# A change to a kernel

A Trainium2 kernel in Tile for eight cores. Each change is traced through the code before it is run; then its result is given, and at the end why.

## The inputs

From the reference program:

~~~python
kernel_name = 'mk_seq_preln_d2_jaxref_r8_7c1e3d'
~~~

The reference program's inputs, by name, type and shape, before any split over the cores:

~~~text
L0_attn_x: bfloat16 [8, 512, 256]
L0_attn_Wq: bfloat16 [256, 256]
L0_attn_Wk: bfloat16 [256, 64]
L0_attn_Wv: bfloat16 [256, 64]
L0_attn_Wo: bfloat16 [256, 256]
L0_ffn_router_w: bfloat16 [32, 256]
L0_ffn_w_gate: bfloat16 [32, 256, 96]
L0_ffn_w_up: bfloat16 [32, 256, 96]
L0_ffn_w_down: bfloat16 [32, 96, 256]
L1_attn_w_qkv: bfloat16 [256, 768]
L1_attn_b_qkv: bfloat16 [768]
L1_attn_w_out: bfloat16 [256, 256]
L1_attn_b_out: bfloat16 [256]
L1_ffn_gate_w: bfloat16 [16, 256]
L1_ffn_w1: bfloat16 [16, 176, 256]
L1_ffn_w2: bfloat16 [16, 256, 176]
L1_ffn_w3: bfloat16 [16, 176, 256]
L1_ffn_sw1: bfloat16 [352, 256]
L1_ffn_sw2: bfloat16 [256, 352]
L1_ffn_sw3: bfloat16 [352, 256]
~~~

## The kernel

This version passes the check below.

~~~python
import numpy as np
import ml_dtypes
import concourse.bass as bass
import concourse.tile as tile
from concourse import mybir
F32 = mybir.dt.float32
BF = mybir.dt.bfloat16
U32 = mybir.dt.uint32
ALU = mybir.AluOpType
AF = mybir.ActivationFunctionType
AX = mybir.AxisListType
PSUM = bass.MemoryType.PSUM
EPS = 1e-5
def input_shard_spec():
    return {"L0_attn_x": (("core_a", "core_b", "hbm"), None, None)}
def _tables():
    t = np.arange(512, dtype=np.float64)[:, None]
    inv = 1.0 / 10000.0 ** (np.arange(8, dtype=np.float64) / 8)
    ang = t * inv
    cos = np.concatenate([np.cos(ang), np.cos(ang)], 1)
    sin = np.concatenate([-np.sin(ang), np.sin(ang)], 1)
    tab = np.stack([cos, sin], 1).reshape(4, 128, 32).transpose(1, 0, 2).reshape(128, 128)
    iota = np.tile(np.arange(16), (128, 1))
    f = np.concatenate([tab, iota, np.full((128, 1), -0.5)], 1).astype(np.float32)
    b = np.eye(128).astype(ml_dtypes.bfloat16)
    return f, b
class K:
    def __init__(self, tc, ins, outs):
        self.tc, self.nc, self.ins, self.outs = tc, tc.nc, ins, outs
    def load(self, P):
        nc, ins = self.nc, self.ins
        f, b = _tables()
        fd = nc.inline_tensor(f, name="ftab")
        bd = nc.inline_tensor(b, name="btab")
        D = nc.sync.dma_start
        x0 = P.tile([128, 4, 256], BF, name="x0")
        xs = ins["L0_attn_x"][0].rearrange("(t p) d -> p t d", p=128)
        D(out=x0[:, 0:2, :], in_=xs[:, 0:2])
        ft = P.tile([128, 145], F32, name="ft")
        D(out=ft[:], in_=fd[:])
        idn = P.tile([128, 128], BF, name="idn")
        D(out=idn[:], in_=bd[:])
        wqkv0 = P.tile([128, 2, 384], BF, name="wqkv0")
        kt = lambda a: a.rearrange("(k p) n -> p k n", p=128)
        D(out=wqkv0[:, :, 0:256], in_=kt(ins["L0_attn_Wq"][:]))
        D(out=wqkv0[:, :, 256:320], in_=kt(ins["L0_attn_Wk"][:]))
        D(out=wqkv0[:, :, 320:384], in_=kt(ins["L0_attn_Wv"][:]))
        D(out=x0[:, 2:4, :], in_=xs[:, 2:4])
        wo0 = P.tile([128, 2, 256], BF, name="wo0")
        D(out=wo0[:], in_=kt(ins["L0_attn_Wo"][:]))
        rw = P.tile([32, 256], BF, name="rw")
        D(out=rw[:], in_=ins["L0_ffn_router_w"][:])
        gw = P.tile([16, 256], BF, name="gw")
        D(out=gw[:], in_=ins["L1_ffn_gate_w"][:])
        wg = P.tile([128, 2, 32, 96], BF, name="wg")
        wu = P.tile([128, 2, 32, 96], BF, name="wu")
        wd = P.tile([128, 2, 12, 256], BF, name="wd")
        wdd = ins["L0_ffn_w_down"][:].rearrange("e i d -> (e i) d").rearrange("(g p t) d -> p g t d", g=2, p=128)
        for g in range(2):
            es = slice(g * 16, g * 16 + 16)
            for w, nm in ((wg, "L0_ffn_w_gate"), (wu, "L0_ffn_w_up")):
                for k in range(2):
                    D(out=w[:, k, es, :], in_=ins[nm][es].rearrange("e (k p) i -> p k e i", p=128)[:, k])
            D(out=wd[:, g], in_=wdd[:, g])
        wqkv1 = P.tile([128, 2, 768], BF, name="wqkv1")
        D(out=wqkv1[:], in_=kt(ins["L1_attn_w_qkv"][:]))
        wo1 = P.tile([128, 2, 256], BF, name="wo1")
        D(out=wo1[:], in_=kt(ins["L1_attn_w_out"][:]))
        bias1 = P.tile([1, 1024], BF, name="bias1")
        D(out=bias1[:, 0:768], in_=ins["L1_attn_b_qkv"][:].unsqueeze(0))
        D(out=bias1[:, 768:1024], in_=ins["L1_attn_b_out"][:].unsqueeze(0))
        w1n, w3n = (P.tile([128, 2, 2816], BF, name=n) for n in ("w1t", "w3t"))
        w2n = P.tile([128, 2, 16, 176], BF, name="w2n")
        s1n, s3n = (P.tile([128, 2, 352], BF, name=n) for n in ("s1t", "s3t"))
        s2n = P.tile([128, 2, 352], BF, name="s2n")
        w1d, w3d = (ins[n][:].rearrange("e i d -> (e i) d") for n in ("L1_ffn_w1", "L1_ffn_w3"))
        for k in range(2):
            ks = slice(k * 128, k * 128 + 128)
            nc.sync.dma_start_transpose(out=w1n[:, k, :], in_=w1d[:, ks])
            nc.sync.dma_start_transpose(out=w3n[:, k, :], in_=w3d[:, ks])
            nc.sync.dma_start_transpose(out=s1n[:, k, :], in_=ins["L1_ffn_sw1"][:, ks])
            nc.sync.dma_start_transpose(out=s3n[:, k, :], in_=ins["L1_ffn_sw3"][:, ks])
        for k in range(2):
            ks = slice(k * 128, k * 128 + 128)
            D(out=w2n[:, k], in_=ins["L1_ffn_w2"][:, ks, :].rearrange("e p i -> p e i"))
            D(out=s2n[:, k, :], in_=ins["L1_ffn_sw2"][ks, :])
        self.__dict__.update({k: v for k, v in locals().items() if k not in ("self", "nc", "ins")})
        ones = P.tile([1, 128], BF, name="ones")
        nc.vector.memset(ones[:], 1.0)
        self.ones = ones
        self.kpad = [P.tile([128, 512], BF, name=f"kpad{i}") for i in range(4)]
        for t in self.kpad:
            nc.gpsimd.memset(t[:], 0.0)
        self.va = [P.tile([128, 4, 4, 17], BF, name="va0"), P.tile([128, 4, 16, 17], BF, name="va1")]
        for t in self.va:
            nc.gpsimd.memset(t[:, :, :, 16:17], 1.0)
        self.QT = P.tile([128, 2, 512], BF, name="QT")
        self.KT = P.tile([128, 4, 512], BF, name="KT")
        self.rl = P.tile([128, 2, 2, 2, 16], F32, name="rl")
        self.rwT = P.tile([128, 2, 32], BF, name="rwT")
        self.gwT = P.tile([128, 2, 16], BF, name="gwT")
        self.w2t = P.tile([128, 22, 256], BF, name="w2t")
        self.s2t = P.tile([128, 3, 256], BF, name="s2t")
    def mt(self, shape, dtype=F32):
        return self.pm.tile(shape, dtype, name="m", tag="m")
    def prep(self):
        nc = self.nc
        m = self.mt([128, 2, 64], BF)
        for k in range(2):
            nc.tensor.transpose(m[:, k, 0:32], self.rw[:, k * 128 : k * 128 + 128], self.idn[:32, :32])
            nc.tensor.transpose(m[:, k, 32:48], self.gw[:, k * 128 : k * 128 + 128], self.idn[:16, :16])
        nc.vector.tensor_copy(self.rwT[:], m[:, :, 0:32])
        nc.vector.tensor_copy(self.gwT[:], m[:, :, 32:48])
    def prep_w2(self, n, n_of):
        nc = self.nc
        w2f = self.w2n[:].rearrange("p k e i -> p k (e i)")
        ts = list(range(22))[n * 22 // n_of : (n + 1) * 22 // n_of]
        for a in range(0, len(ts), 4):
            tt = ts[a : a + 4]
            m = self.mt([128, 4, 256], BF)
            for j, t in enumerate(tt):
                for k in range(2):
                    nc.tensor.transpose(m[:, j, k * 128 : k * 128 + 128], w2f[:, k, t : t + 127 * 22 + 1 : 22], self.idn[:])
            nc.vector.tensor_copy(self.w2t[:, tt[0] : tt[0] + len(tt), :], m[:, : len(tt), :])
        if n == n_of - 1:
            m = self.mt([128, 3, 256], BF)
            for j, c in enumerate((128, 128, 96)):
                for k in range(2):
                    nc.tensor.transpose(m[:c, j, k * 128 : k * 128 + 128], self.s2n[:, k, j * 128 : j * 128 + c], self.idn[:])
            nc.vector.tensor_copy(self.s2t[:, 0:2, :], m[:, 0:2, :])
            nc.vector.tensor_copy(self.s2t[:96, 2, :], m[:96, 2, :])
    def lnT(self, src, dst):
        nc, W = self.nc, self.W
        st = W.tile([128, 6], F32, name="st")
        nc.vector.bn_stats(st[:], src)
        mv = W.tile([128, 2], F32, name="mv")
        nc.vector.bn_aggr(mv[:], st[:])
        ve = W.tile([128, 1], F32, name="ve")
        nc.vector.tensor_scalar(ve[:], mv[:, 1:2], EPS, None, op0=ALU.add)
        rs = W.tile([128, 1], F32, name="rs")
        nc.gpsimd.tensor_tensor(rs[:], ve[:], self.ft[:, 144:145], op=ALU.pow)
        xn = W.tile([128, 256], BF, name="xn")
        nc.vector.tensor_scalar(xn[:], src, mv[:, 0:1], rs[:], op0=ALU.subtract, op1=ALU.mult)
        m = self.mt([128, 2, 128], BF)
        for k in range(2):
            nc.tensor.transpose(m[:, k, :], xn[:, k * 128 : k * 128 + 128], self.idn[:])
        nc.scalar.copy(dst, m[:])
    def proj(self, l, i):
        nc, W = self.nc, self.W
        ts = slice(i * 128, i * 128 + 128)
        xT = W.tile([128, 2, 128], BF, name="xT")
        self.lnT(self.x0[:, i, :] if l == 0 else self.xr[i][:], xT[:])
        qb = W.tile([128, 256], BF, name="qb")
        kp = self.kpad[i]
        kpo = kp[:].rearrange("p (v g c) -> p v g c", v=2, g=8)
        if l == 0:
            m = self.mt([128, 384])
            for k in range(2):
                nc.tensor.matmul(m[:], xT[:, k, :], self.wqkv0[:, k, :], start=(k == 0), stop=(k == 1))
            nc.scalar.copy(self.va[0][:, i, :, 0:16], m[:, 320:384].rearrange("p (h d) -> p h d", d=16))
            cs = self.ft[:, i * 32 : i * 32 + 32].rearrange("p (a j d) -> p a j d", a=2, j=2)
            v = m[:, 0:320].rearrange("p (h j d) -> p h j d", j=2, d=8)
            bc = lambda a: cs[:, a].unsqueeze(1).to_broadcast([128, 20, 2, 8])
            t1 = W.tile([128, 20, 2, 8], F32, name="t1")
            t2 = W.tile([128, 20, 2, 8], F32, name="t2")
            nc.vector.tensor_tensor(t1[:], v, bc(0), op=ALU.mult)
            nc.vector.tensor_tensor(t2[:], v[:, :, ::-1, :], bc(1), op=ALU.mult)
            f1 = t1[:].rearrange("p h j d -> p (h j d)")
            f2 = t2[:].rearrange("p h j d -> p (h j d)")
            nc.vector.tensor_tensor(qb[:], f1[:, 0:256], f2[:, 0:256], op=ALU.add)
            kk = lambda f: f[:, 256:320].rearrange("p (h d) -> p h d", d=16).unsqueeze(2).to_broadcast([128, 4, 2, 16])
            for vv in range(2):
                o = kpo[:, vv].rearrange("p (h u) c -> p h u c", u=2)[:, :, :, vv * 16 : vv * 16 + 16]
                nc.gpsimd.tensor_tensor(o, kk(f1), kk(f2), op=ALU.add)
        else:
            m = self.mt([128, 512])
            for k in range(2):
                nc.tensor.matmul(m[:], xT[:, k, :], self.wqkv1[:, k, 0:512], start=(k == 0), stop=False)
            nc.tensor.matmul(m[:], self.ones[:], self.bias1[:, 0:512], start=False, stop=True)
            nc.scalar.copy(qb[:], m[:, 0:256])
            ki = m[:, 256:512].rearrange("p (g v d) -> p v g d", v=2, d=16)
            for vv in range(2):
                nc.vector.tensor_copy(kpo[:, vv, :, vv * 16 : vv * 16 + 16], ki[:, vv])
            m = self.mt([128, 256])
            for k in range(2):
                nc.tensor.matmul(m[:], xT[:, k, :], self.wqkv1[:, k, 512:768], start=(k == 0), stop=False)
            nc.tensor.matmul(m[:], self.ones[:], self.bias1[:, 512:768], start=False, stop=True)
            nc.scalar.copy(self.va[1][:, i, :, 0:16], m[:].rearrange("p (h d) -> p h d", d=16))
        m = self.mt([128, 6, 128], BF)
        for a in range(2):
            nc.tensor.transpose(m[:, a, :], qb[:, a * 128 : a * 128 + 128], self.idn[:])
        for a in range(4):
            nc.tensor.transpose(m[:, 2 + a, :], kp[:, a * 128 : a * 128 + 128], self.idn[:])
        nc.vector.tensor_copy(self.QT[:, :, ts], m[:, 0:2, :])
        nc.vector.tensor_copy(self.KT[:, :, ts], m[:, 2:6, :])
    def attn(self, l, half):
        nc, W = self.nc, self.W
        qt = [0, 1] if half == 0 else [2, 3]
        q0 = qt[0] * 128
        ysb = [W.tile([128, 256], BF, name=f"ysb{a}") for a in range(2)]
        for T in range(2):
            o = self.po.tile([128, 2, 8, 17], F32, name="o")
            for hl in range(8):
                r, v = hl // 2, hl % 2
                rs = slice(32 * r, 32 * r + 32)
                kv = (2 * T + r // 2) if l == 0 else 8 * T + hl
                pts = []
                for st in range(half + 1):
                    s = self.ps.tile([128, 512], F32, name="s")
                    diag = st == half
                    n = 384 if diag else 512
                    for jj in range(2):
                        j = 2 * st + jj
                        if diag and jj == 1:
                            os, qs = slice(256, 384), slice(q0 + 128, q0 + 256)
                        else:
                            os, qs = slice(jj * 256, jj * 256 + 256), slice(q0, q0 + 256)
                        nc.tensor.matmul(s[:, os], self.KT[rs, 2 * v + T, j * 128 : j * 128 + 128], self.QT[rs, T, qs], start=True, stop=True)
                    p = W.tile([128, 512], BF, name="pT", bufs=6)
                    nc.scalar.activation(p[:, :n], s[:, :n], AF.Exp, scale=0.25)
                    if diag:
                        pd = p[:].rearrange("p (a b) -> p a b", a=2)[:, :, 0:128]
                        nc.gpsimd.affine_select(out=pd, in_=pd, pattern=[[0, 2], [1, 128]], compare_op=ALU.is_ge, fill=0.0, base=0, channel_multiplier=-1)
                    pts.append(p)
                for a in range(2):
                    q = qt[a]
                    for j in range(q + 1):
                        c = (j % 2) * 256 + (a * 128 if not (j == 2 * half + 1) else 0)
                        nc.tensor.matmul(o[:, a, hl, :], pts[j // 2][:, c : c + 128], self.va[l][:, j, kv, :], start=(j == 0), stop=(j == q))
            rl = self.rl[:, l, half, T, :].rearrange("p (a h) -> p a h", a=2)
            nc.vector.reciprocal(rl, o[:, :, :, 16])
            for a in range(2):
                nc.vector.tensor_tensor(
                    ysb[a][:, T * 128 : T * 128 + 128].rearrange("p (h d) -> p h d", d=16),
                    o[:, a, :, 0:16], rl[:, a, :].unsqueeze(2).to_broadcast([128, 8, 16]), op=ALU.mult)
        for a in range(2):
            i = qt[a]
            m = self.mt([128, 2, 128], BF)
            for k in range(2):
                nc.tensor.transpose(m[:, k, :], ysb[a][:, k * 128 : k * 128 + 128], self.idn[:])
            yT = W.tile([128, 2, 128], BF, name="yT")
            nc.scalar.copy(yT[:], m[:])
            m = self.mt([128, 256])
            wo = self.wo0 if l == 0 else self.wo1
            for k in range(2):
                nc.tensor.matmul(m[:], yT[:, k, :], wo[:, k, :], start=(k == 0), stop=(k == 1 and l == 0))
            if l == 1:
                nc.tensor.matmul(m[:], self.ones[:], self.bias1[:, 768:1024], start=False, stop=True)
            xn = self.X.tile([128, 256], F32, name=f"xr{i}", bufs=4)
            nc.vector.tensor_tensor(xn[:], m[:], self.x0[:, i, :] if l == 0 else self.xr[i][:], op=ALU.add)
            self.xr[i] = xn
    def route(self, l, xT):
        nc, W = self.nc, self.W
        E = 32 if l == 0 else 16
        rT = self.rwT if l == 0 else self.gwT
        m = self.mt([128, E])
        for k in range(2):
            nc.tensor.matmul(m[:], xT[:, k, :], rT[:, k, :], start=(k == 0), stop=(k == 1))
        lg = W.tile([128, E], F32, name="lg")
        nc.vector.tensor_copy(lg[:], m[:])
        m8 = W.tile([128, 8], F32, name="m8")
        nc.vector.max(m8[:], lg[:])
        nm = W.tile([128, 1], F32, name="nm")
        nc.vector.tensor_scalar(nm[:], m8[:, 0:1], -1.0, None, op0=ALU.mult)
        ex = W.tile([128, E], F32, name="ex")
        sm = W.tile([128, 2], F32, name="sm")
        we = W.tile([128, E], F32, name="we")
        if l == 0:
            nc.scalar.activation(ex[:], lg[:], AF.Exp, bias=nm[:])
            mr = W.tile([128, E], F32, name="mr")
            nc.vector.match_replace(out=mr[:], in_to_replace=m8[:], in_values=lg[:], imm_value=-3e38)
            nc.vector.scalar_tensor_tensor(we[:], mr[:], -2e38, ex[:], op0=ALU.is_le, op1=ALU.mult, accum_out=sm[:, 0:1])
        else:
            nc.scalar.activation(ex[:], lg[:], AF.Exp, bias=nm[:], accum_out=sm[:, 0:1])
            ix = W.tile([128, 8], U32, name="ix")
            nc.vector.max_index(ix[:], m8[:], lg[:])
            ixf = W.tile([128, 2], F32, name="ixf")
            nc.vector.tensor_copy(ixf[:], ix[:, 0:2])
            mk = W.tile([128, E], F32, name="mk")
            nc.vector.tensor_scalar(mk[:], self.ft[:, 128:144], ixf[:, 0:1], None, op0=ALU.is_equal)
            nc.vector.scalar_tensor_tensor(mk[:], self.ft[:, 128:144], ixf[:, 1:2], mk[:], op0=ALU.is_equal, op1=ALU.add)
            nc.vector.tensor_tensor(we[:], ex[:], mk[:], op=ALU.mult)
        nc.vector.reciprocal(sm[:, 1:2], sm[:, 0:1])
        G = 2 if l == 0 else 1
        R = 8
        we2 = W.tile([128, 2, 16, 8], BF, name="we2")
        src = we[:].rearrange("p (g e) -> p g e", g=G).unsqueeze(3).to_broadcast([128, G, 16, R])
        nc.vector.tensor_scalar(we2[:, :G], src, sm[:, 1:2], 0.5, op0=ALU.mult, op1=ALU.mult)
        return we2, G
    def ffn(self, l, half):
        nc, W = self.nc, self.W
        qt = [0, 1] if half == 0 else [2, 3]
        xT = W.tile([128, 2, 256], BF, name="xTf")
        wb = [W.tile([128, 256], BF, name=f"wb{g}") for g in range(2 - l)]
        for a in range(2):
            cs = slice(a * 128, a * 128 + 128)
            self.lnT(self.xr[qt[a]][:], xT[:, :, cs])
            we2, G = self.route(l, xT[:, :, cs])
            m = self.mt([128, G, 128])
            for g in range(G):
                nc.tensor.matmul(m[:, g, :], we2[:, g].rearrange("p e r -> p (e r)"), self.idn[:], start=True, stop=True)
            for g in range(G):
                nc.scalar.copy(wb[g][:, cs], m[:, g, :])
        steps = []
        if l == 0:
            for g in range(2):
                fg = [w[:, :, g * 16 : g * 16 + 16, :].rearrange("p k e i -> p k (e i)") for w in (self.wg, self.wu)]
                for t in range(0, 12, 2):
                    steps.append(([(fg[0][:, :, t + d : t + d + 127 * 12 + 1 : 12], fg[1][:, :, t + d : t + d + 127 * 12 + 1 : 12], self.wd[:, g, t + d, :], 128) for d in range(2)], wb[g]))
        else:
            sh = [(self.s1n[:, :, c * 128 : c * 128 + n], self.s3n[:, :, c * 128 : c * 128 + n], self.s2t[:n, c, :], n) for c, n in ((0, 128), (1, 128), (2, 96))]
            steps.append((sh[0:2], None))
            steps.append((sh[2:3], None))
            for t in range(0, 22, 2):
                steps.append(([(self.w1n[:, :, t + d : t + d + 127 * 22 + 1 : 22], self.w3n[:, :, t + d : t + d + 127 * 22 + 1 : 22], self.w2t[:, t + d, :], 128) for d in range(2)], wb[0]))
        y = self.py.tile([128, 2, 256], F32, name="y")
        first = True
        for si, (tl, w) in enumerate(steps):
            P = tl[0][3]
            n = len(tl)
            g = self.pg.tile([128, 2, 256], F32, name="g", tag="g")
            u = self.pg.tile([128, 2, 256], F32, name="u", tag="g")
            for d, (a, b, c, pp) in enumerate(tl):
                for k in range(2):
                    nc.tensor.matmul(g[:pp, d, :], a[:, k, :], xT[:, k, :], start=(k == 0), stop=(k == 1))
                for k in range(2):
                    nc.tensor.matmul(u[:pp, d, :], b[:, k, :], xT[:, k, :], start=(k == 0), stop=(k == 1))
            th = W.tile([128, 2, 256], BF, name="th", bufs=3)
            nc.scalar.activation(th[:P, :n], g[:P, :n], AF.Tanh, scale=0.5)
            uw = W.tile([128, 2, 256], BF, name="uw", bufs=3)
            if w is not None:
                nc.vector.tensor_tensor(uw[:], u[:], w[:].unsqueeze(1).to_broadcast([128, 2, 256]), op=ALU.mult)
            else:
                nc.vector.tensor_scalar(uw[:P, :n], u[:P, :n], 0.5, None, op0=ALU.mult)
            gg = W.tile([128, 2, 256], BF, name="gg", bufs=3)
            nc.vector.scalar_tensor_tensor(gg[:P, :n], th[:P, :n], 1.0, g[:P, :n], op0=ALU.add, op1=ALU.mult)
            h = W.tile([128, 2, 256], BF, name="h", bufs=4)
            nc.gpsimd.tensor_tensor(h[:P, :n], gg[:P, :n], uw[:P, :n], op=ALU.mult)
            last = si == len(steps) - 1
            for d, (a, b, c, pp) in enumerate(tl):
                for q in range(2):
                    nc.tensor.matmul(y[:, q, :], h[:pp, d, q * 128 : q * 128 + 128], c, start=first, stop=(last and d == n - 1), skip_group_check=True)
                    first = False
        for a in range(2):
            i = qt[a]
            if l == 0:
                xn = self.X.tile([128, 256], F32, name=f"xr{i}", bufs=4)
                nc.vector.tensor_tensor(xn[:], y[:, a, :], self.xr[i][:], op=ALU.add)
                self.xr[i] = xn
            else:
                nc.vector.tensor_tensor(self.xo[:, i, :], y[:, a, :], self.xr[i][:], op=ALU.add)
def kernel(tc, ins, outs):
    nc = tc.nc
    s = K(tc, ins, outs)
    with tc.sbuf_pool(name="P", bufs=1) as P:
        s.load(P)
        s.xo = P.tile([128, 4, 256], BF, name="xo")
        every = P.tile([128, 8, 1024], BF, name="every")
        with tc.sbuf_pool(name="W", bufs=2) as s.W, tc.sbuf_pool(name="X", bufs=4) as s.X, \
             tc.psum_pool(name="pg", bufs=3) as s.pg, tc.psum_pool(name="py", bufs=1) as s.py, \
             tc.psum_pool(name="ps", bufs=2) as s.ps, tc.psum_pool(name="po", bufs=1) as s.po, \
             tc.psum_pool(name="pm", bufs=1) as s.pm:
            s.xr = [None] * 4
            for i in range(4):
                s.proj(0, i)
            s.attn(0, 0)
            s.prep()
            s.ffn(0, 0)
            s.attn(0, 1)
            s.ffn(0, 1)
            s.proj(1, 0)
            s.proj(1, 1)
            s.attn(1, 0)
            s.prep_w2(0, 1)
            s.ffn(1, 0)
            s.proj(1, 2)
            s.proj(1, 3)
            s.attn(1, 1)
            s.ffn(1, 1)
        with tc.collective(replica_groups=[list(range(8))], shared_outs=[every[:]], sems=1) as cc:
            (recv,) = cc.sems
            inc = cc.remote_dma_broadcast_einops(every[:], s.xo[:].rearrange("p t d -> p (t d)"), remote_sem=recv, repeat="R p f -> S p R f")
            cc.wait_inc(recv, 16, acquire=[every[:]])
        ov = outs[0].rearrange("r (t p) d -> p r t d", p=128)
        for r in range(8):
            nc.sync.dma_start(out=ov[:, r], in_=every[:, r, :].rearrange("p (t d) -> p t d", t=4))
~~~

## The check

Each version is built for the chip and then run in the instruction-level simulator with its race detector on. The run must end, and the outputs must be finite and agree with the reference within bounds. A version can fail by a data race, a semaphore race, a deadlock, NaN or inf, wrong values, a read of memory that it has not written, or a refusal by the build. The simulator fills memory that was never written with NaN and refuses most reads of bytes that still belong to an earlier tile. Tile gives a tile its slot at its first write; tiles of one tag take their slots in the order in which the code first writes them, while other ready work may be reordered; a deadlock over slots is found when the kernel is built.

## Change 1, to the kernel above

~~~diff
--- before.py
+++ after.py
@@ -102,8 +102,13 @@
         self.w2t = P.tile([128, 22, 256], BF, name="w2t")
         self.s2t = P.tile([128, 3, 256], BF, name="s2t")
     def mt(self, shape, dtype=F32):
-        return self.pm.tile(shape, dtype, name="m", tag="m")
+        if self.sfx == "f":
+            return self.pg.tile(shape, dtype, name="mf", tag="g")
+        return self.ps.tile(shape, dtype, name="m", tag="s")
+    def wt(self, shape, dtype, name):
+        return self.W.tile(shape, dtype, name=name + self.sfx)
     def prep(self):
+        self.sfx = "a"
         nc = self.nc
         m = self.mt([128, 2, 64], BF)
         for k in range(2):
@@ -111,41 +116,41 @@
             nc.tensor.transpose(m[:, k, 32:48], self.gw[:, k * 128 : k * 128 + 128], self.idn[:16, :16])
         nc.vector.tensor_copy(self.rwT[:], m[:, :, 0:32])
         nc.vector.tensor_copy(self.gwT[:], m[:, :, 32:48])
-    def prep_w2(self, n, n_of):
+    def prep_w2(self, c):
         nc = self.nc
         w2f = self.w2n[:].rearrange("p k e i -> p k (e i)")
-        ts = list(range(22))[n * 22 // n_of : (n + 1) * 22 // n_of]
-        for a in range(0, len(ts), 4):
-            tt = ts[a : a + 4]
+        tt = list(range(22))[4 * c : 4 * c + 4]
+        if tt:
             m = self.mt([128, 4, 256], BF)
             for j, t in enumerate(tt):
                 for k in range(2):
                     nc.tensor.transpose(m[:, j, k * 128 : k * 128 + 128], w2f[:, k, t : t + 127 * 22 + 1 : 22], self.idn[:])
             nc.vector.tensor_copy(self.w2t[:, tt[0] : tt[0] + len(tt), :], m[:, : len(tt), :])
-        if n == n_of - 1:
+        else:
             m = self.mt([128, 3, 256], BF)
-            for j, c in enumerate((128, 128, 96)):
+            for j, n in enumerate((128, 128, 96)):
                 for k in range(2):
-                    nc.tensor.transpose(m[:c, j, k * 128 : k * 128 + 128], self.s2n[:, k, j * 128 : j * 128 + c], self.idn[:])
+                    nc.tensor.transpose(m[:n, j, k * 128 : k * 128 + 128], self.s2n[:, k, j * 128 : j * 128 + n], self.idn[:])
             nc.vector.tensor_copy(self.s2t[:, 0:2, :], m[:, 0:2, :])
             nc.vector.tensor_copy(self.s2t[:96, 2, :], m[:96, 2, :])
     def lnT(self, src, dst):
-        nc, W = self.nc, self.W
-        st = W.tile([128, 6], F32, name="st")
+        nc = self.nc
+        st = self.wt([128, 6], F32, "st")
         nc.vector.bn_stats(st[:], src)
-        mv = W.tile([128, 2], F32, name="mv")
+        mv = self.wt([128, 2], F32, "mv")
         nc.vector.bn_aggr(mv[:], st[:])
-        ve = W.tile([128, 1], F32, name="ve")
+        ve = self.wt([128, 1], F32, "ve")
         nc.vector.tensor_scalar(ve[:], mv[:, 1:2], EPS, None, op0=ALU.add)
-        rs = W.tile([128, 1], F32, name="rs")
+        rs = self.wt([128, 1], F32, "rs")
         nc.gpsimd.tensor_tensor(rs[:], ve[:], self.ft[:, 144:145], op=ALU.pow)
-        xn = W.tile([128, 256], BF, name="xn")
+        xn = self.wt([128, 256], BF, "xn")
         nc.vector.tensor_scalar(xn[:], src, mv[:, 0:1], rs[:], op0=ALU.subtract, op1=ALU.mult)
         m = self.mt([128, 2, 128], BF)
         for k in range(2):
             nc.tensor.transpose(m[:, k, :], xn[:, k * 128 : k * 128 + 128], self.idn[:])
         nc.scalar.copy(dst, m[:])
     def proj(self, l, i):
+        self.sfx = "a"
         nc, W = self.nc, self.W
         ts = slice(i * 128, i * 128 + 128)
         xT = W.tile([128, 2, 128], BF, name="xT")
@@ -194,19 +199,20 @@
         nc.vector.tensor_copy(self.QT[:, :, ts], m[:, 0:2, :])
         nc.vector.tensor_copy(self.KT[:, :, ts], m[:, 2:6, :])
     def attn(self, l, half):
+        self.sfx = "a"
         nc, W = self.nc, self.W
         qt = [0, 1] if half == 0 else [2, 3]
         q0 = qt[0] * 128
         ysb = [W.tile([128, 256], BF, name=f"ysb{a}") for a in range(2)]
         for T in range(2):
             o = self.po.tile([128, 2, 8, 17], F32, name="o")
-            for hl in range(8):
+            for hl in (0, 2, 4, 6, 1, 3, 5, 7):
                 r, v = hl // 2, hl % 2
                 rs = slice(32 * r, 32 * r + 32)
                 kv = (2 * T + r // 2) if l == 0 else 8 * T + hl
                 pts = []
                 for st in range(half + 1):
-                    s = self.ps.tile([128, 512], F32, name="s")
+                    s = self.ps.tile([128, 512], F32, name="s", tag="s")
                     diag = st == half
                     n = 384 if diag else 512
                     for jj in range(2):
@@ -216,7 +222,7 @@
                         else:
                             os, qs = slice(jj * 256, jj * 256 + 256), slice(q0, q0 + 256)
                         nc.tensor.matmul(s[:, os], self.KT[rs, 2 * v + T, j * 128 : j * 128 + 128], self.QT[rs, T, qs], start=True, stop=True)
-                    p = W.tile([128, 512], BF, name="pT", bufs=6)
+                    p = W.tile([128, 512], BF, name="pT", bufs=8)
                     nc.scalar.activation(p[:, :n], s[:, :n], AF.Exp, scale=0.25)
                     if diag:
                         pd = p[:].rearrange("p (a b) -> p a b", a=2)[:, :, 0:128]
@@ -287,7 +293,8 @@
         src = we[:].rearrange("p (g e) -> p g e", g=G).unsqueeze(3).to_broadcast([128, G, 16, R])
         nc.vector.tensor_scalar(we2[:, :G], src, sm[:, 1:2], 0.5, op0=ALU.mult, op1=ALU.mult)
         return we2, G
-    def ffn(self, l, half):
+    def dispatch(self, l, half):
+        self.sfx = "a"
         nc, W = self.nc, self.W
         qt = [0, 1] if half == 0 else [2, 3]
         xT = W.tile([128, 2, 256], BF, name="xTf")
@@ -301,6 +308,13 @@
                 nc.tensor.matmul(m[:, g, :], we2[:, g].rearrange("p e r -> p (e r)"), self.idn[:], start=True, stop=True)
             for g in range(G):
                 nc.scalar.copy(wb[g][:, cs], m[:, g, :])
+        return xT, wb
+    def ffn(self, l, half, disp, inter=()):
+        self.sfx = "f"
+        inter = list(inter)
+        nc, W = self.nc, self.W
+        qt = [0, 1] if half == 0 else [2, 3]
+        xT, wb = disp
         steps = []
         if l == 0:
             for g in range(2):
@@ -336,6 +350,8 @@
             nc.vector.scalar_tensor_tensor(gg[:P, :n], th[:P, :n], 1.0, g[:P, :n], op0=ALU.add, op1=ALU.mult)
             h = W.tile([128, 2, 256], BF, name="h", bufs=4)
             nc.gpsimd.tensor_tensor(h[:P, :n], gg[:P, :n], uw[:P, :n], op=ALU.mult)
+            if inter and si % 2:
+                inter.pop(0)()
             last = si == len(steps) - 1
             for d, (a, b, c, pp) in enumerate(tl):
                 for q in range(2):
@@ -358,25 +374,29 @@
         every = P.tile([128, 8, 1024], BF, name="every")
         with tc.sbuf_pool(name="W", bufs=2) as s.W, tc.sbuf_pool(name="X", bufs=4) as s.X, \
              tc.psum_pool(name="pg", bufs=3) as s.pg, tc.psum_pool(name="py", bufs=1) as s.py, \
-             tc.psum_pool(name="ps", bufs=2) as s.ps, tc.psum_pool(name="po", bufs=1) as s.po, \
-             tc.psum_pool(name="pm", bufs=1) as s.pm:
+             tc.psum_pool(name="ps", bufs=3) as s.ps, tc.psum_pool(name="po", bufs=1) as s.po:
             s.xr = [None] * 4
-            for i in range(4):
-                s.proj(0, i)
+            s.prep()
+            s.proj(0, 0)
+            s.proj(0, 1)
             s.attn(0, 0)
-            s.prep()
-            s.ffn(0, 0)
+            d0a = s.dispatch(0, 0)
+            s.proj(0, 2)
+            s.proj(0, 3)
             s.attn(0, 1)
-            s.ffn(0, 1)
+            d0b = s.dispatch(0, 1)
+            s.ffn(0, 0, d0a)
             s.proj(1, 0)
             s.proj(1, 1)
             s.attn(1, 0)
-            s.prep_w2(0, 1)
-            s.ffn(1, 0)
+            d1a = s.dispatch(1, 0)
+            s.ffn(0, 1, d0b, [lambda c=c: s.prep_w2(c) for c in (6, 0, 1, 2, 3, 4, 5)])
             s.proj(1, 2)
             s.proj(1, 3)
             s.attn(1, 1)
-            s.ffn(1, 1)
+            d1b = s.dispatch(1, 1)
+            s.ffn(1, 0, d1a)
+            s.ffn(1, 1, d1b)
         with tc.collective(replica_groups=[list(range(8))], shared_outs=[every[:]], sems=1) as cc:
             (recv,) = cc.sems
             inc = cc.remote_dma_broadcast_einops(every[:], s.xo[:].rearrange("p t d -> p (t d)"), remote_sem=recv, repeat="R p f -> S p R f")
~~~

### Trace

1. The diff, hunk by hunk.
   - `mt` drops the `pm` pool. It takes tag "s" of `ps`, or tag "g" of `pg` when `self.sfx == "f"`. `wt` adds a suffix to W names.
   - `prep` sets `sfx` to "a".
   - `prep_w2(c)` handles four columns of `w2t` per call, or `s2t` when its list is empty.
   - `lnT` takes its small tiles through `wt`.
   - `proj` and `attn` set `sfx`. `attn` reorders `hl`, tags `s` as "s" and gives `pT` 8 slots.
   - `ffn` is split into `dispatch` (`xTf`, `wb`) and `ffn(l, half, disp, inter)`. `ffn` pops one callable at odd `si`.
   - `kernel` has `ps` at 3, no `pm`, and a new call order.

2. PSUM banks. Before: pg 3 + py 1 + ps 2 + po 1 + pm 1 = 8. After: 3 + 1 + 3 + 1 = 8. The largest `mt` shapes are [128,512] F32 and [128,4,256] BF, each 2048 bytes, which is one bank. The Trainium skill's PSUM page gives eight banks of 2 KiB, so the space fits.

3. Is `sfx` set before `mt` first reads it? `s.prep()` is now the first call after `load`, and its first line is `self.sfx = "a"`. `load` calls no `mt`. `lnT` runs only from `proj` and `dispatch`, both "a", so the names are `sta`, `mva`, `vea`, `rsa` and `xna`, all distinct. Closed.

4. Can tag "s" deadlock? In `proj(0,0)` the tiles are the `lnT` m, the 384-column m and the six-block m. Each is read out before the next is required. In `attn(0,1)` two `s` tiles per head are freed by their `Exp`. `pT` holds two per head in 8 slots, freed by the head's own matmuls into `o`. The second `o` waits only for the reciprocal and multiplies of the first. No tile waits on a later one, so no cycle.

5. Does the new `hl` order break accumulation in `o`? For each (a, hl) the loop `for j in range(q + 1)` runs with `start=(j == 0)`, as a complete group before the next. A start clears the bits of the bank, but groups already finished keep their data. Head columns 17·hl are unaffected by order. Heads 0, 2, 4, 6 use row slices 0, 32, 64, 96, each into its own `s` tile; reuse of a slot waits for the `Exp`, which follows the earlier matmul. `kv` is computed from `hl` itself. Closed.

6. Do the dispatch tiles live long enough? `xTf`, `wb0` and `wb1` have 2 slots. `d0a` and `d0b` fill both. `dispatch(1,0)` reuses `d0a`'s slot after `ffn(0,0)` has been written in the code. `dispatch(1,1)` reuses `d0b`'s slot after `ffn(0,1)`. For `wb1` there are only two tiles. Closed.

7. Is `xr` right at each read? `dispatch(0,0)` follows `attn(0,0)`, and `attn(0,1)` touches only `xr[2]`, `xr[3]`. `ffn(0,0)` updates `xr[0:2]` before `proj(1,0)`. `ffn(0,1)` updates `xr[2:4]` before `proj(1,2)`. `proj(1,0)` overwrites KT and QT columns 0 to 255 only after their readers in `attn(0,0)` and `attn(0,1)` in code order, and Tile orders the overlap. `attn(1,0)` reads j = 0 and 1 only. Values agree.

8. Does the interleaved `mf` tile harm tag "g"? In step `si` the order is `g`, `u`, tanh, `uw`, `gg`, `h`, then the callable. Every reader of `g` and `u` is already written, and `mf` takes the third slot and is freed by its copy. `y` is in another bank, so transposes there do not clear its bits. Closed.

9. Who writes each column of `w2t`, and how many callables run? The list is `(6, 0, 1, 2, 3, 4, 5)`, seven entries. The condition is `if inter and si % 2`. For l = 0 the steps are 2 values of g times `range(0, 12, 2)`, six each, so 12 steps, si 0 to 11.
   - si = 1 pops c = 6: `range(22)[24:28]` is empty, so `s2t` is written.
   - si = 3 pops c = 0: columns 0 to 3.
   - si = 5 pops c = 1: columns 4 to 7. si = 7 pops c = 2: 8 to 11.
   - si = 9 pops c = 3: 12 to 15.
   - si = 11 pops c = 4: 16 to 19.

   Six pops leave c = 5, which is `range(22)[20:24]` = 20, 21.

10. Is the leftover run elsewhere? After the step loop `ffn` goes straight to `for a in range(2)` and the residual add. `ffn(1, 0, d1a)` and `ffn(1, 1, d1b)` pass no `inter`, and `inter = list(inter)` is local. No memset covers `w2t`; `load` only allocates it. The old `prep_w2(0, 1)` covered all 22 columns, and that call is removed. So `w2t[:, 20:22, :]` has no writer.

11. Who reads it? In `ffn(1,0)` the steps are two shared ones plus `range(0, 22, 2)`. The last has t = 20 and uses `self.w2t[:, t + d, :]` with d = 0, 1 as the moving operand of the `y` matmul. That is 512 elements per partition of bytes never written, on every core and schedule. With NaN fill the whole `y` sum becomes NaN, in `xo` and then the outputs.

12. Remaining: SBUF. `pT` grows by 2 × 1024 bytes; `P` comes to about 133 KB, W and X to roughly 55 KB, well under 208 KiB. The collective is untouched.

13. Forecast. The slots, banks and reordering close. One fault stands, certain on all schedules: seven callables meet six odd steps, so columns 20 and 21 of `w2t` are read unwritten in layer 1. The read of unwritten memory comes first; NaN would be its consequence.

Verdict before the run: it reads memory that it has not written, or goes out of bounds (chance of passing: 3 in 100).

### Result

The version read memory that it had not written, or went out of bounds.

~~~text
concourse.bass_interp.WorkerFailure: Worker process crashed during simulation: 1 (exit code 1), 2 (exit code 1), 3 (exit code 1), 4 (exit code 1), 5 (exit code 1), 6 (exit code 1), 7 (exit code 1), 8 (exit code 1)
Worker 1 raised RuntimeError: Attempt to read data for sbuf tensor w2t_171 (id: 37) accessed memory that's uninitialized
(The other workers' errors are in this exception's `raised`, and on stderr.)
~~~

## Trying a fix

Steps 9 to 11 found this fault: `w2t_171` in the message is `w2t`, whose columns 20 and 21 belong to the seventh callable, c = 5. A repair must run every callable; draining `inter` after the step loop does so for any count and keeps the interleaving.

~~~diff
--- before.py
+++ after.py
@@ -358,4 +358,6 @@
                     nc.tensor.matmul(y[:, q, :], h[:pp, d, q * 128 : q * 128 + 128], c, start=first, stop=(last and d == n - 1), skip_group_check=True)
                     first = False
+        for f in inter:
+            f()
         for a in range(2):
             i = qt[a]
~~~

Six callables still run inside the loop and the seventh writes columns 20 and 21 before `ffn(1, 0, d1a)` reads them. It adds one `mf` tile in tag "g", whose slot is freed by readers already written, so no bank is added and no cycle over slots arises. The other `ffn` calls have an empty list. The remaining risk is a race or slot fault that the early crash hid. Chance of passing: 91 in 100.

The patched version passed the check.

The run confirms that with the drain loop all seven callables run and `w2t[:, 20:22, :]` is written before it is read; the patched version was not run on a chip. The patch cures the fault by adding the missing writes; Tile orders them before their readers. It gives up a part of the interleaving: c = 5 now comes after the last step's matmuls into `y` in the code. The drain loop is one possible repair: what must hold is that every column is written before it is read, so a direct call `s.prep_w2(5)` before `s.ffn(1, 0, d1a)` would also supply the missing columns; that form was not run.

## Why change 1 failed

The rule is a count: a list that a loop pops under a condition is finished only if the condition holds at least as often as the list is long, unless something runs the rest. It follows from `if inter and si % 2:` and the local `inter`. Before the change `s.prep_w2(0, 1)` covered all 22 columns in one call. A chip would multiply two of the 22 routed tiles by whatever those bytes held.

The trace in hindsight. The forecast was right, and steps 9 to 11 decided it.

Step 7 has a slip: `proj(1,0)` overwrites only columns 0 to 127 of KT and QT, and `proj(1,1)` overwrites 128 to 255. Both still follow `attn(0,1)` in the code, so the conclusion holds. Step 1 says four columns per call of `prep_w2(c)`, but c = 5 has only two, as step 9 counts. Step 12 rests on an estimate, "roughly 55 KB" for W and X, not on a sum; the build did reach simulation, so space did not refuse it.

The first run already settled the doubts over PSUM banks and slot deadlock for the failing version, since its program was simulated. Steps 5 to 8, on accumulation, tile lifetimes, values and the interleaved `mf`, are supported by the patched version, which keeps those lines and passed.

To carry over. When a block of setup work is split into callables that a loop pops under a condition, count the trips that meet the condition against the length of the list, and find who writes the slices of any callable left over.
